# A change to a kernel

A Trainium2 kernel in raw Bass. Each change is traced through the code before it is run; then its result is given, and at the end why.

## The kernel

This version passes the check below. Parts that the changes do not touch are left out, as marked.

~~~python
import math
from contextlib import ExitStack
import concourse.bass as bass
from concourse import mybir
class Plan:
    def __init__(self):
        self.steps = {"pe": [], "act": [], "dve": [], "pool": [], "sp": []}
        self.reached = {}
        self.sems = {}
        self.waited = {}
    def add(self, lane, name, issue):
        assert name not in self.reached, name
        self.steps[lane].append((issue, True))
        self.reached[name] = (self.sems[lane], sum(marks for _, marks in self.steps[lane]))
    def load(self, name, stream, count, issue):
        assert name not in self.reached, name
        sem, total = self.sems[stream]
        total += 16 * count
        self.sems[stream] = (sem, total)
        self.steps["sp"].append((lambda e, s=sem: issue(e, s), False))
        self.reached[name] = (sem, total)
    def need(self, engine, *names):
        for name in names:
            sem, count = self.reached[name]
            key = (id(engine), id(sem))
            if self.waited.get(key, 0) < count:
                engine.wait_ge(sem, count)
                self.waited[key] = count
    def run(self, lane, engine):
        for issue, marks in self.steps[lane]:
# ... lines 31 to 33 left out
def attention_and_mixture_kernel(nc, x, ctx_in, q_norm_w, k_norm_w, w_out, w_router, w_gate, w_up,
# ... lines 35 to 39 left out
    P = 128
    B, T, C = x.shape
    KVW = ctx_in.shape[2]
    D = rope_cos.shape[1]
    HALF = D // 2
    KV = KVW // D
    G = C // D // KV
    TT = T // P
    NT = B * TT
    KC = C // P
    NC = B * KV
    NH = NC * G
    NE = w_router.shape[1]
# ... lines 53 to 64 left out
    VS = PARTS + 2
# ... lines 66 to 68 left out
    LEAD = 6
    BASE = [sum(T - P * j for j in range(k)) for k in range(TT)]
    PW = sum(T - P * k for k in range(TT))
    XW = BASE[2]
    YW = PW - XW
    plan = Plan()
    need, add = plan.need, plan.add
    common = ExitStack()
    with common:
        def sb_in(stack):
            return lambda name, shape, dt=F32: stack.enter_context(nc.sbuf_tensor(name, shape, dt))
        sb = sb_in(common)
        x1 = sb("x1", [P, NT, C])
        raw = sb("raw", [P, KC, 2 * I])
# ... lines 83 to 92 left out
        sb = sb_in(att_mem)
        cos_t = sb("cos_t", [P, TT, D])
        sin_t = sb("sin_t", [P, TT, D])
        ident16 = sb("ident16", [P, P], BF16)
        mask_kq = sb("mask_kq", [P, P], BF16)
        mask_qk = sb("mask_qk", [P, T])
# ... lines 99 to 105 stand in the diff
        ssk = sb("ssk", [P, 2, TT])
        sc = sb("sc", [P, 2, 8, TT])
# ... lines 108 to 114 stand in the diff
        k_st = sb("k_st", [ROWS, KR, T], F32R)
        vp = sb("vp", [P, 2, TT, KV, VS], BF16)
        vr = sb("vr", [P, TT, KVW])
        mx = sb("mx", [P, 2, TT, G])
        mhl = sb("mhl", [P, 2, TT, 2 * G], F32R)
        m_t = sb("m_t", [2 * G, T], F32R)
        p32 = sb("p32", [P, 2, PW])
        p_h = sb("p_h", [P, 2, PW], F16)
        p_l = sb("p_l", [P, 2, PW], F16)
        osb = sb("osb", [P, 2, G, TT, VS])
        rinv = sb("rinv", [P, 2, G, TT])
        att = sb("att", [P, TT, P])
        o_h = sb("o_h", [P, KV, T], F32R)
        o_l = sb("o_l", [P, KV, T], F32R)
        wo_h = sb("wo_h", [P, KC, C], F32R)
        wo_l = sb("wo_l", [P, KC, C], F32R)
        att_mem.close()
        ffn_mem = ExitStack()
        sb = sb_in(ffn_mem)
        t_h = sb("t_h", [P, KC, NT * P], F32R)
        t_l = sb("t_l", [P, KC, NT * P], F32R)
        macc = sb("macc", [P, NT, I])
        w_h = sb("w_h", [P, 2, KC, 2 * I], F32R)
        w_l = sb("w_l", [P, 2, KC, 2 * I], F32R)
# ... lines 139 to 142 left out
        wt = sb("wt", [P, NT, NK])
# ... lines 144 to 148 left out
        wd_h = sb("wd_h", [P, I // P, C], F32R)
        wd_l = sb("wd_l", [P, I // P, C], F32R)
        first_mem = ExitStack()
        sb = sb_in(first_mem)
        rt_w = sb("rt_w", [P, KC, 2 * NE], F32R)
        xn = sb("xn", [P, 2, C])
# ... lines 155 to 164 left out
        sb = sb_in(last_mem)
        ws_h = sb("ws_h", [P, NS * I // P, C], F32R)
        ws_l = sb("ws_l", [P, NS * I // P, C], F32R)
# ... lines 168 to 177 left out
        y_bank = [bank[4], bank[5]]
        def sem(name):
            return common.enter_context(nc.semaphore(name))
# ... lines 181 to 190 stand in the diff
                e.memset(mask_qk[:], 0.0)
                e.memset(ident[:], 0.0)
                e.memset(ident16[:], 0.0)
# ... lines 194 to 196 left out
            def shapes(e):
                need(e, "zeroed")
                for m in (ident, ident16):
                    e.affine_select(out=m[:], in_=m[:], compare_op=ALU.not_equal, fill=1.0, base=0,
                                    pattern=[[-1, P]], channel_multiplier=1)
                e.affine_select(out=mask_kq[:], in_=mask_kq[:], compare_op=ALU.is_ge, fill=NEG,
                                base=0, pattern=[[1, P]], channel_multiplier=-1)
                tri = mask_qk[:, T - P:T]
                return e.affine_select(out=tri, in_=tri, compare_op=ALU.is_ge, fill=NEG,
# ... lines 206 to 218 left out
            def after_ones(e):
                need(e, "ones")
                return e.memset(half_neg, -0.5)
# ... lines 222 to 247 stand in the diff
            e.dma_start(cos_t[:], rope_cos.rearrange("(t p) d -> p t d", p=P)).then_inc(s, 16)
            e.dma_start(sin_t[:], rope_sin.rearrange("(t p) d -> p t d", p=P)).then_inc(s, 16)
            e.dma_start(wk_b[:], k_norm_w.partition_broadcast(P)).then_inc(s, 16)
            e.dma_start(wq_b[:], q_norm_w.partition_broadcast(P)).then_inc(s, 16)
        def key_scale(b):
            r = b % 2
            for t in range(TT):
                def ssq(e, t=t):
                    need(e, ("ctx", b))
                    if b >= 2:
                        need(e, ("k_eps", b - 2))
                    if b >= 1:
# ... lines 260 to 266 stand in the diff
                if b >= 2:
                    need(e, ("k_tables", b - 2))
                return e.tensor_scalar(k_eps, ssk[:, r, :], EPS, None, ALU.add)
            add("pool", ("k_eps", b), eps)
            def power(e):
                need(e, ("k_eps", b))
                return e.tensor_tensor(r_k, k_eps, half_neg[:, 0:TT], ALU.pow)
            add("pool", ("k_pow", b), power)
            scaled_tables(b, "k", 1, r_k, ("k_pow", b), ("rope", b - 2, 0))
        def query_scale(b):
            r = b % 2
# ... lines 278 to 298 stand in the diff
                need(e, ("agg", b, TT - 1), "consts")
                if b >= 2:
                    need(e, ("q_tables", b - 2))
# ... lines 302 to 307 left out
            def sq1(e):
                need(e, ("pow_b", b))
                return e.tensor_tensor(v1, var, r_ln, ALU.mult)
            add("pool", ("sq1", b), sq1)
            def sq2(e):
                need(e, ("sq1", b))
                return e.tensor_tensor(v2, v1, r_ln, ALU.mult)
            add("pool", ("sq2", b), sq2)
            def eps2(e):
                need(e, ("sq2", b))
                return e.tensor_scalar(v1, v2, EPS, None, ALU.add)
            add("pool", ("eps2", b), eps2)
            def pow_q(e):
                need(e, ("eps2", b))
                return e.tensor_tensor(s_rms, v1, half_neg[:, 0:TT], ALU.pow)
# ... lines 323 to 327 left out
            scaled_tables(b, "q", 0, s_q, ("scale_q", b), ("rope", b - 2, KV))
# ... lines 329 to 335 left out
                                           scale.unsqueeze(2).broadcast_to([P, TT, D]), ALU.mult)
                return last
            add("pool", (name + "_tables", b), tables)
# ... lines 339 to 352 stand in the diff
                else:
                    need(e, ("center", b, TT - 1), "tables_in")
                if prev >= 0:
                    need(e, ("rope", pb, pi))
                return e.tensor_tensor(rw_b[:, q], src, wb, ALU.mult)
            add("pool", ("rope_w", b, i), weigh)
            def cosine(e):
                need(e, ("rope_w", b, i), ("k_tables" if i == 0 else "q_tables", b))
                if prev >= 0:
# ... lines 362 to 382 stand in the diff
            n = len(m_items) - 1
            return m_bank[n % 2], (m_items[n - 2] if n >= 2 else None)
        def turn_in(b, i):
            n = b * (KV + 1) + i
            q = n % 2
            dst, before = take_m_bank(("turned_l", b, i))
            def turn(e):
                need(e, ("rope", b, i), "masks")
                if before:
                    need(e, before)
                for t in range(TT):
                    last = e.transpose(dst[:, t * P:(t + 1) * P], r1_b[:, q, t, :], ident[:])
                return last
            add("pe", ("turn", b, i), turn)
            def split_h(e):
                need(e, ("turn", b, i))
# ... lines 399 to 402 left out
            def split_l(e):
                need(e, ("turned_h", b, i))
# ... lines 405 to 411 stand in the diff
                    def stack_k(e, s, j=j, c=c):
                        need(e, ("turned_l", b, i))
                        if c >= KR:
                            need(e, ("pass_b", (c - KR) * G + G - 1))
                        for row, part in ((0, turned_h), (D, turned_l), (2 * D, turned_h)):
                            e.dma_start(f32(k_st[row:row + D, c % KR, :]),
                                        f32(part[j * D:(j + 1) * D, q, :])).then_inc(s, 16)
                    plan.load(("k_st", c), f"k{c % KR}", 3, stack_k)
            else:
                c = b * KV + i - 1
                def stack_q(e, s):
                    need(e, ("turned_l", b, i))
                    if c >= QR:
                        need(e, ("pass_b", (c - QR) * G + G - 1))
                    for j in range(G):
                        for row, part in ((0, turned_h), (D, turned_h), (2 * D, turned_l)):
                            e.dma_start(f32(q_st[row:row + D, c % QR, j, :]),
                                        f32(part[j * D:(j + 1) * D, q, :])).then_inc(s, 16)
                plan.load(("q_st", c), f"q{c % QR}", 3 * G, stack_q)
            stacked = [("k_st", b * KV + j) for j in range(KV)] if i == 0 else [("q_st", b * KV + i - 1)]
            aliases[("stacked", n)] = stacked
        def values(b):
            r = b % 2
            part = lambda k: vp[:, r, :, :, k * D:(k + 1) * D]
            heads = lambda ap: ap.rearrange("p t (h d) -> p t h d", d=D)
            def v1(e):
                need(e, ("ctx", b))
# ... lines 439 to 457 stand in the diff
            def scores(e):
                need(e, ("k_st", c), ("q_st", c))
                if i >= 2:
                    need(e, ("max", (i - 2) // TT, (i - 2) % TT))
                w = max((t + 1) * P, 2 * P)
                return e.matmul(a_bank[i % 2][:, 0:w], q_st[0:MAXROW, c % QR, j, t * P:(t + 1) * P],
                                k_st[0:MAXROW, c % KR, 0:w], start=True, stop=True)
            add("pe", ("pass_a", n, t), scores)
        def row_max(n, t):
            c, j = n // G, n % G
            s, width = a_bank[(n * TT + t) % 2], (t + 1) * P
            def largest(e):
                need(e, ("pass_a", n, t), "masks")
                if c >= 2 and j == 0 and t == 0:
                    need(e, ("m_lo", c - 2))
# ... lines 473 to 492 stand in the diff
                    need(e, before)
                for t in range(TT):
                    last = e.transpose(dst[0:2 * G, t * P:(t + 1) * P], f32(mhl[:, r, t, :]), ident[:])
                return last
            add("pe", ("m_turn", c), m_turn)
            def m_out(e):
                need(e, ("m_turn", c))
                if c >= 1:
                    need(e, ("m_rows", c - 1))
                return e.activation(m_t[:], dst[0:2 * G, :], ACT.Copy)
            add("act", ("m_t", c), m_out)
            def rows(e, s):
                need(e, ("m_t", c))
                if c >= QR:
                    need(e, ("pass_b", (c - QR) * G + G - 1))
                for k in range(2):
                    e.dma_start(f32(q_st[MAXROW + k:MAXROW + k + 1, c % QR, :, :]),
                                f32(m_t[k * G:(k + 1) * G, :])).then_inc(s, 16)
            plan.load(("m_rows", c), f"m{r}", 2, rows)
        def pass_b(n):
            c, j, r = n // G, n % G, n % 2
            def tile_scores(e, k, out_ap, q0, mask_at):
                e.matmul(out_ap, k_st[:, c % KR, k * P:(k + 1) * P], q_st[:, c % QR, j, q0:T],
                         start=True, stop=True)
                return e.matmul(mask_at, ident16[:], mask_kq[:], start=False, stop=True,
                                skip_group_check=True)
            def scores_x(e):
                need(e, ("m_rows", c), "masks", "ones")
                if n >= 1:
                    need(e, ("exp_x16", n - 1))
                for k in range(2):
                    last = tile_scores(e, k, pair[:, BASE[k]:BASE[k] + T - k * P], k * P,
                                       pair[:, BASE[k]:BASE[k] + P])
                return last
            add("pe", ("pass_bx", n), scores_x)
            def scores_y(e):
                if n >= 1:
                    need(e, ("exp_y16", n - 1))
                tile_scores(e, 3, b_bank[:, P:3 * P], 2 * P, b_bank[:, 2 * P:3 * P])
                return tile_scores(e, 2, b_bank[:, 0:2 * P], 2 * P, b_bank[:, 0:P])
            add("pe", ("pass_b", n), scores_y)
            for name, src, at, width in (("x", pair, 0, XW), ("y", b_bank, XW, YW)):
                def exp32(e, name=name, src=src, at=at, width=width):
                    need(e, ("pass_bx" if name == "x" else "pass_b", n), "zeroed")
                    if n >= 2:
                        need(e, (f"p_l{name}", n - 2))
                    return e.activation(p32[:, r, at:at + width], src[:, 0:width], ACT.Exp,
                                        bias=log256, scale=SCALE)
                add("act", (f"exp_{name}32", n), exp32)
                def exp16(e, name=name, src=src, at=at, width=width):
                    if n >= 2:
                        need(e, ("pv", n - 2))
                    return e.activation(p_h[:, r, at:at + width], src[:, 0:width], ACT.Exp,
                                        bias=log256, scale=SCALE)
                add("act", (f"exp_{name}16", n), exp16)
        def low_part(n, name):
            r = n % 2
            cols = slice(0, XW) if name == "x" else slice(XW, PW)
            def low(e):
                need(e, (f"exp_{name}16", n))
# ... lines 553 to 559 stand in the diff
            def pv(e):
                need(e, ("p_ly", n), ("v3", b))
                if n >= 1:
                    need(e, ("osb", n - 1))
                for t in range(TT):
                    for k in range(t + 1):
                        for m, p in enumerate((p_h, p_l)):
                            at = BASE[k] + (t - k) * P
                            last = e.matmul(v_bank[:, t * VS:t * VS + VS - 1], p[:, r, at:at + P],
                                            vp[:, b % 2, k, kv, 0:VS - 1],
                                            start=(k == 0 and m == 0), stop=(k == t and m == 1))
                return last
            add("pe", ("pv", n), pv)
            def evacuate(e):
                need(e, ("pv", n))
                if c >= 2 and j == 0:
                    need(e, ("norm", c - 2))
                src = v_bank[:, 0:TT * VS].rearrange("p (t v) -> p t v", v=VS)[:, :, 0:VS - 1]
                return e.activation(osb[:, c % 2, j, :, 0:VS - 1], src, ACT.Copy)
            add("act", ("osb", n), evacuate)
        def combine(c):
            r, kv = c % 2, c % KV
            b = c // KV
            part = lambda k: osb[:, r, :, :, k * D:(k + 1) * D]
            dst = att[:].rearrange("p t (h d) -> p h t d", d=D)
            def inverse(e):
                need(e, ("osb", c * G + G - 1))
# ... lines 587 to 593 stand in the diff
            add("pool", ("add12", c), add12)
            def add3(e):
                need(e, ("add12", c))
                return e.tensor_tensor(part(0), part(0), part(2), ALU.add)
            add("pool", ("add3", c), add3)
            def norm(e):
                need(e, ("add3", c), ("rinv", c))
                if c >= 1:
                    need(e, ("o_turn", c - 1))
                return e.tensor_tensor(dst, part(0), rinv[:, r].unsqueeze(3).broadcast_to([P, G, TT, D]),
                                       ALU.mult)
            add("pool", ("norm", c), norm)
        def turn_out(c):
            r, kv, b = c % 2, c % KV, c // KV
            dst_m, before = take_m_bank(("o_l", c))
            def turn(e):
                need(e, ("norm", c), before)
# ... lines 611 to 613 left out
            add("pe", ("o_turn", c), turn)
            def split_h(e):
                need(e, ("o_turn", c))
                if b >= 1:
                    need(e, ("proj", b * TT - 1))
                return e.activation(o_h[:, kv, :], dst_m[:], ACT.Copy)
            add("act", ("o_h", c), split_h)
            def split_l(e):
                need(e, ("o_h", c))
# ... lines 623 to 629 stand in the diff
            def proj(e):
                need(e, ("o_l", b * KV + KV - 1), before, ("wo_l", KC - 1))
                for k in range(KC):
                    rows = slice(t * P, (t + 1) * P)
                    for m, (o, w) in enumerate(((o_h, wo_h), (o_h, wo_l), (o_l, wo_h))):
                        last = e.matmul(dst[:], o[:, k, rows], w[:, k, :], start=(k == 0 and m == 0),
                                        stop=(k == KC - 1 and m == 2))
# ... lines 637 to 651 stand in the diff
                    if before:
                        need(e, before)
                    for t in range(KC):
                        last = e.transpose(dst[:, t * P:(t + 1) * P], raw[:, t, k * P:(k + 1) * P],
                                           ident[:])
                    return last
                add("pe", ("wo_turn", k), turn)
                def split_h(e, k=k, dst=dst):
                    need(e, ("wo_turn", k))
                    return e.activation(wo_h[:, k, :], dst[:], ACT.Copy)
                add("act", ("wo_h", k), split_h)
# ... lines 663 to 674 stand in the diff
            add("dve", "amp_sq", square)
            def power(e):
                need(e, "amp_sq")
                return e.tensor_tensor(amp_s[:], amp[:, :, 0], amp[:, :, 1], ALU.add)
            add("dve", "amp_s", power)
            def total(e):
                need(e, "amp_s")
                return e.tensor_reduce(es[:, 1:2], amp_s[:], AX.X, ALU.add)
            add("dve", "amp_sum", total)
            def eps(e):
                need(e, "amp_sum")
                return e.tensor_scalar(es[:, 2:3], es[:, 1:2], EPS_FFN, None, ALU.add)
            add("dve", "amp_eps", eps)
            def inverse(e):
                need(e, "amp_eps")
                return e.reciprocal(es[:, 3:4], es[:, 2:3])
            add("dve", "amp_inv", inverse)
            def scaled(e):
                need(e, "amp_inv")
                return e.tensor_scalar(mixs[:], amp_s[:], es[:, 3:4], es[:, 0:1], ALU.mult, ALU.mult)
            add("dve", "mixs", scaled)
        attention_over = [("x1", NT - 1), ("proj", NT - 1), ("p_ly", NH - 1), ("norm", NC - 1),
                          ("osb", NH - 1), ("m_rows", NC - 1)]
        raw_uses = []
        def split_weights(name, source, dst_h, dst_l, slots, ready):
            for h in range(0, slots, 2):
                n = len(raw_uses)
                side = n % 2
                src = raw[:, 2 * side:2 * side + min(2, slots - h), :]
                def load(e, s, h=h, n=n, src=src):
                    need(e, ("wo_turn", KC - 1))
                    if n >= 2:
                        need(e, raw_uses[n - 2])
                    for dst, part in source(h, src):
                        e.dma_start(dst, part).then_inc(s, 16)
                plan.load((name, "raw", h), f"raw{side}", len(source(h, src)), load)
                for k in range(h, min(h + 2, slots)):
                    def split_h(e, k=k, h=h, src=src):
                        need(e, (name, "raw", h), *ready)
                        return e.activation(dst_h(k), src[:, k - h, :], ACT.Copy)
                    add("act", (name, "h", k), split_h)
                    def split_l(e, k=k, h=h, src=src):
                        need(e, (name, "h", k), *ready)
                        return e.tensor_tensor(dst_l(k), src[:, k - h, :], f32(dst_h(k)), ALU.subtract)
                    add("dve", (name, "l", k), split_l)
                raw_uses.append((name, "l", min(h + 1, slots - 1)))
        def chunk_weights(w):
# ... lines 722 to 725 left out
            ready = [("unit", w - 2, NT - 1)] if w >= 2 else attention_over
            split_weights(("w", w), source, lambda k: w_h[:, w % 2, k, :], lambda k: w_l[:, w % 2, k, :],
                          KC, ready)
        def router_weights():
            n = len(raw_uses)
            side = n % 2
            src = raw[:, 2 * side, :].rearrange("p (k n) -> p k n", n=NE)
            def load(e, s):
                if n >= 2:
                    need(e, raw_uses[n - 2])
                need(e, ("wo_turn", KC - 1))
                e.dma_start(src, w_router.rearrange("(k p) n -> p k n", p=P)).then_inc(s, 16)
            plan.load("rt_raw", f"raw{side}", 1, load)
            def split_h(e):
                need(e, "rt_raw", *attention_over)
                return e.activation(rt_w[:, :, 0:NE], src, ACT.Copy)
            add("act", "rt_h", split_h)
            def split_l(e):
                need(e, "rt_h")
                return e.tensor_tensor(rt_w[:, :, NE:2 * NE], src, f32(rt_w[:, :, 0:NE]), ALU.subtract)
            add("dve", "rt_l", split_l)
            raw_uses.append("rt_l")
        def down_weights():
            def source_of(m):
                return lambda h, dst: [(dst, m[h * P:(h + 2) * P, :].rearrange("(k p) n -> p k n", p=P))]
            split_weights("wd", source_of(w_down), lambda k: wd_h[:, k, :], lambda k: wd_l[:, k, :],
                          I // P, attention_over)
# ... lines 753 to 759 left out
        def normalize(g):
            r = g % 2
            def bn(e):
# ... lines 763 to 765 left out
            def agg(e):
# ... lines 767 to 781 left out
            def norm(e):
# ... lines 783 to 788 left out
        def turn_x(g):
            r = g % 2
            dst, before = take(f_items, f_bank, ("t_l", g))
            view = dst[:].rearrange("p (k n) -> p k n", n=P)
            cols = slice(g * P, (g + 1) * P)
            def turn(e):
# ... lines 795 to 805 left out
            def split_l(e):
# ... lines 807 to 809 left out
        def route(g):
            r = g % 2
            dst, before = take(y_items, y_bank, ("logits", g))
# ... lines 813 to 896 left out
        def mix_weights(g):
            r = g % 2
            dst, before = take(f_items, f_bank, ("cf_t", g))
            def turn(e):
# ... lines 901 to 922 left out
        def unit(w, g):
            n = len(g_items)
            r = n % 2
            dst, before = take(g_items, g_bank, ("gb", w, g))
# ... lines 927 to 946 left out
            def first(e):
# ... lines 948 to 976 left out
        def turn_down(g):
            r = g % 2
            blocks = [("m", k) for k in range(I // P)] + [("s", k) for k in range(NS * I // P)]
            for half in range(2):
                part = blocks[half * 3:half * 3 + 3]
                dst, before = take(f_items, f_bank, ("d_l", g, half))
                def turn(e, part=part, dst=dst, before=before):
                    need(e, ("gb", NW - 1, g), ("gb", NW - 2, g), ("acc", NK - 1, g))
                    if before:
                        need(e, before)
                    for i, (kind, k) in enumerate(part):
                        src = macc[:, g, k * P:(k + 1) * P] if kind == "m" else hs[:, r, k * P:(k + 1) * P]
                        last = e.transpose(dst[:, i * P:(i + 1) * P], src, ident[:])
                    return last
                name = ("d_turn", g) if half else ("d_turn0", g)
                add("pe", name, turn)
# ... lines 993 to 1000 left out
                def split_l(e, half=half, view=view, rows=rows):
# ... lines 1002 to 1005 left out
                add("dve", ("d_l", g, half), split_l)
        def down(g):
            r = g % 2
            dst, before = take(y_items, y_bank, ("done", g))
            weights = ([(wd_h[:, k, :], wd_l[:, k, :]) for k in range(I // P)]
                       + [(ws_h[:, k, :], ws_l[:, k, :]) for k in range(NS * I // P)])
            def mm(e):
                need(e, ("d_l", g, 1), ("d_l", g, 0), ("wd", "l", I // P - 1),
                     ("ws", "l", NS * I // P - 1), before)
# ... lines 1015 to 1020 left out
            def finish(e):
                need(e, ("down", g))
                return e.tensor_tensor(x1[:, g, :], x1[:, g, :], dst[:], ALU.add)
            add("dve", ("done", g), finish)
            def store(e, s):
                need(e, ("done", g))
                b, t = g // TT, g % TT
                e.dma_start(out[b, t * P:(t + 1) * P, :], x1[:, g, :]).then_inc(s, 16)
            plan.load(("stored", g), f"out{g % 2}", 1, store)
        aliases = {}
        plain_need = plan.need
        def need_with_aliases(engine, *names):
            for name in names:
# ... lines 1034 to 1102 stand in the diff
            if 0 <= tick + 4 < NT:
                normalize(tick + 4)
            if 0 <= tick + 3 < NT:
                turn_x(tick + 3)
            if 0 <= tick < NT:
                mix_weights(tick)
            if 0 <= tick + 2 < NT:
                route(tick + 2)
            if 0 <= tick < NT:
# ... lines 1112 to 1114 left out
        for w in range(1, NK):
            for g in range(NT):
# ... lines 1117 to 1122 left out
        for g in range(NT + 1):
            if g < NT:
# ... lines 1125 to 1131 left out
        def finish_all(e, s):
            need(e, ("stored", NT - 1), ("stored", NT - 2))
        plan.load("end", "out0", 0, finish_all)
        with nc.Block() as block:
            @block.sync
            def _(e):
                plan.run("sp", e)
            @block.gpsimd
            def _(e):
                plan.run("pool", e)
            @block.scalar
            def _(e):
                plan.run("act", e)
            @block.vector
            def _(e):
                plan.run("dve", e)
            @block.tensor
            def _(e):
                plan.run("pe", e)
# ... lines 1151 to 1161 left out
def kernel(**inputs):
# ... lines 1163 to 1169 left out
    for name, a in given + [("rope_cos", cos), ("rope_sin", sin)]:
        arrays[f"in_{name}"] = a
        args.append(nc.dram_tensor(f"in_{name}", a.shape, mybir.dt.from_np(a.dtype),
                                   kind="ExternalInput").ap())
    shape = given[0][1].shape
    args.append(nc.dram_tensor("out", shape, mybir.dt.float32, kind="ExternalOutput").ap())
# ... lines 1176 to 1178 left out
~~~

## The check

Each version is built for the chip and then run in the instruction-level simulator with its race detector on. The run must end, and the outputs must be finite and agree with the reference within bounds. A version can fail by a data race, a semaphore race, a deadlock, NaN or inf, wrong values, a read of memory that it has not written, or a refusal by the build. The simulator fills memory that was never written with NaN and refuses most reads of bytes that still belong to an earlier tile. The race detector takes semaphore waits and drains, with what follows from them, as order. Queue order serves between TensorE's matmuls and transposes, except in the row-tile case below; on another engine it does not order a compute instruction's write after an earlier compute instruction's read, whatever the distance. It also counts as data races, when nothing orders them, two engines on one PSUM bank and 32-partition quadrant, reads included; two matmuls from different row tiles of one tiling mode into one bank and quadrant; and two Pool instructions in which different Q7 cores both read or both write the same 16 partitions, the cores being counted from each operand's start partition. A wait on an engine's compute instruction covers its earlier compute instructions. Most reads of SBUF or PSUM bytes last written under another tensor's name are refused, padding included.

## Change 1, to the kernel above

~~~diff
--- before.py
+++ after.py
@@ -99,7 +99,7 @@
         junk = sb("junk", [P, TT, KVW], BF16)
         wq_b = sb("wq_b", [P, C])
         wk_b = sb("wk_b", [P, KVW])
-        xc = sb("xc", [P, 2, TT, C])
+        xc = sb("xc", [P, TT, C])
         ct = sb("ct", [P, 2, TT, KVW])
         stats = sb("stats", [P, 2, TT, 6])
         mv = sb("mv", [P, 2, TT, 2])
@@ -108,7 +108,7 @@
         csq = sb("csq", [P, 2, 2, 2, TT, D])
         rw_b = sb("rw_b", [P, 2, TT, P])
         r1_b = sb("r1_b", [P, 2, TT, P])
-        r2_b = sb("r2_b", [P, TT, P])
+        r2_b = sb("r2_b", [P, 2, TT, P])
         turned_h = sb("turned_h", [P, 2, T], F32R)
         turned_l = sb("turned_l", [P, 2, T], F32R)
         q_st = sb("q_st", [ROWS, QR, G, T], F32R)
@@ -181,10 +181,16 @@
         for lane in plan.steps:
             plan.sems[lane] = sem(f"{lane}_done")
         for stream in (["consts", "wo", "amps", "router", "out0", "out1", "raw0", "raw1", "m0", "m1"]
-                       + [f"x{t}" for t in range(TT)] + ["x_b1", "c_b0", "c_b1"]
+                       + [f"x{t}" for t in range(TT)] + [f"x_b{b}" for b in range(1, B)] + ["c_b0", "c_b1"]
                        + [f"q{i}" for i in range(QR)] + [f"k{i}" for i in range(KR)]):
             plan.sems[stream] = (sem(f"{stream}_landed"), 0)
         f32 = lambda ap: ap.bitcast(F32)
+        queue = []
+        def fill(name, issue):
+            queue.append((name, issue))
+        def fill_gap(steps=1):
+            for _ in range(min(steps, len(queue))):
+                add("dve", *queue.pop(0))
         def constants():
             def masks(e):
                 e.memset(log256, PBIAS)
@@ -222,26 +228,24 @@
             add("pool", "consts", after_ones)
         def load_batch(b, what):
             r = b % 2
-            def tile_of_x(t):
-                def go(e, s):
-                    e.dma_start(xc[:, r, t, :], x[b, t * P:(t + 1) * P, :]).then_inc(s, 16)
-                return go
             def load_ctx(e, s):
                 if b >= 2:
                     need(e, ("v3", b - 2), ("rope_w", b - 2, 0))
                 e.dma_start(ct[:, r], ctx_in[b].rearrange("(t p) n -> p t n", p=P)).then_inc(s, 16)
             def load_x(e, s):
-                if b >= 2:
-                    need(e, ("x1", (b - 2) * TT + TT - 1))
-                e.dma_start(xc[:, r], x[b].rearrange("(t p) n -> p t n", p=P)).then_inc(s, 16)
+                e.dma_start(x1[:, b * TT:(b + 1) * TT, :],
+                            x[b].rearrange("(t p) n -> p t n", p=P)).then_inc(s, 16)
+            def tile_of_x(t):
+                def go(e, s):
+                    e.dma_start(x1[:, t, :], x[b, t * P:(t + 1) * P, :]).then_inc(s, 16)
+                return go
             if what == "ctx":
                 plan.load(("ctx", b), f"c_b{r}", 1, load_ctx)
             elif b == 0:
                 for t in range(TT):
                     plan.load(("x", b, t), f"x{t}", 1, tile_of_x(t))
             else:
-                stream = "x_b1" if r else "x0"
-                plan.load(("x", b, 0), stream, 1, load_x)
+                plan.load(("x", b, 0), f"x_b{b}", 1, load_x)
                 for t in range(1, TT):
                     plan.reached[("x", b, t)] = plan.reached[("x", b, 0)]
         def load_constants(e, s):
@@ -260,7 +264,7 @@
                         need(e, ("ssq", b - 1, t))
                     return e.tensor_tensor_reduce(junk[:, t, :], ct[:, r, t, :], ct[:, r, t, :],
                                                   1.0 / KVW, 0.0, ALU.mult, ALU.add, ssk[:, r, t:t + 1])
-                add("dve", ("ssq", b, t), ssq)
+                fill(("ssq", b, t), ssq)
             k_eps, r_k = sc[:, r, 1, :], sc[:, r, 3, :]
             def eps(e):
                 need(e, ("ssq", b, TT - 1), "consts")
@@ -278,21 +282,23 @@
             for t in range(TT):
                 def bn(e, t=t):
                     need(e, ("x", b, t))
-                    return e.bn_stats(stats[:, r, t, :], xc[:, r, t, :])
-                add("dve", ("bn", b, t), bn)
+                    return e.bn_stats(stats[:, r, t, :], x1[:, b * TT + t, :])
+                fill(("bn", b, t), bn)
             for t in range(TT):
                 def agg(e, t=t):
                     need(e, ("bn", b, t))
                     if b >= 2 and t == 0:
                         need(e, ("eps2", b - 2))
                     return e.bn_aggr(mv[:, r, t, :], stats[:, r, t, :])
-                add("dve", ("agg", b, t), agg)
+                fill(("agg", b, t), agg)
             for t in range(TT):
                 def center(e, t=t):
                     need(e, ("agg", b, t))
-                    return e.tensor_scalar(xc[:, r, t, :], xc[:, r, t, :], mv[:, r, t, 0:1], None,
+                    if b >= 1:
+                        need(e, ("rope_w", b - 1, KV))
+                    return e.tensor_scalar(xc[:, t, :], x1[:, b * TT + t, :], mv[:, r, t, 0:1], None,
                                            ALU.subtract)
-                add("dve", ("center", b, t), center)
+                fill(("center", b, t), center)
             var = mv[:, r, :, 1]
             v_eps, r_ln, v1, v2, s_rms, s_q = (sc[:, r, i, :] for i in (0, 2, 4, 5, 6, 7))
             def eps1(e):
@@ -339,14 +345,13 @@
         def rope(b, i):
             r, n = b % 2, b * (KV + 1) + i
             q = n % 2
-            src = ct[:, r] if i == 0 else xc[:, r, :, (i - 1) * P:i * P]
+            src = ct[:, r] if i == 0 else xc[:, :, (i - 1) * P:i * P]
             w = wk_b[:] if i == 0 else wq_b[:, (i - 1) * P:i * P]
             cs, sn = csq[:, r, 1 if i == 0 else 0, 0], csq[:, r, 1 if i == 0 else 0, 1]
             wb = w.unsqueeze(1).broadcast_to([P, TT, P])
             heads = lambda ap: ap.rearrange("p t (h d) -> p t h d", d=D)
             prev = n - 2
             pb, pi = prev // (KV + 1), prev % (KV + 1)
-            lb, li = (n - 1) // (KV + 1), (n - 1) % (KV + 1)
             def weigh(e):
                 if i == 0:
                     need(e, ("ctx", b), "tables_in")
@@ -362,21 +367,23 @@
                     need(e, ("turn", pb, pi))
                 return e.tensor_tensor(heads(r1_b[:, q]), heads(rw_b[:, q]),
                                        cs.unsqueeze(2).broadcast_to([P, TT, P // D, D]), ALU.mult)
-            add("dve", ("rope_c", b, i), cosine)
             def sine(e):
                 need(e, ("rope_w", b, i), ("k_tables" if i == 0 else "q_tables", b))
-                if n >= 1:
-                    need(e, ("rope", lb, li))
+                if prev >= 0:
+                    need(e, ("rope", pb, pi))
                 for lo, hi in ((0, HALF), (HALF, 0)):
                     last = e.tensor_tensor(
-                        heads(r2_b[:])[:, :, :, lo:lo + HALF], heads(rw_b[:, q])[:, :, :, hi:hi + HALF],
+                        heads(r2_b[:, q])[:, :, :, lo:lo + HALF], heads(rw_b[:, q])[:, :, :, hi:hi + HALF],
                         sn[:, :, lo:lo + HALF].unsqueeze(2).broadcast_to([P, TT, P // D, HALF]), ALU.mult)
                 return last
             add("pool", ("rope_s", b, i), sine)
             def total(e):
                 need(e, ("rope_c", b, i), ("rope_s", b, i))
-                return e.tensor_tensor(r1_b[:, q], r1_b[:, q], r2_b[:], ALU.add)
-            add("dve", ("rope", b, i), total)
+                return e.tensor_tensor(r1_b[:, q], r1_b[:, q], r2_b[:, q], ALU.add)
+            def on_vector():
+                fill(("rope_c", b, i), cosine)
+                fill(("rope", b, i), total)
+            later[("rope", b, i)] = on_vector
         m_items = []
         def take_m_bank(reader):
             m_items.append(reader)
@@ -405,7 +412,7 @@
                 if n >= 2:
                     need(e, ("stacked", n - 2))
                 return e.tensor_tensor(turned_l[:, q, :], dst[:], f32(turned_h[:, q, :]), ALU.subtract)
-            add("dve", ("turned_l", b, i), split_l)
+            fill(("turned_l", b, i), split_l)
             if i == 0:
                 for j in range(KV):
                     c = b * KV + j
@@ -439,19 +446,19 @@
                 if b >= 2:
                     need(e, ("pv", (b - 1) * KV * G - 1))
                 return e.tensor_copy(part(0), heads(ct[:, r]))
-            add("dve", ("v1", b), v1)
+            fill(("v1", b), v1)
             def rest(e):
                 need(e, ("v1", b))
                 return e.tensor_tensor(heads(vr[:]), heads(ct[:, r]), part(0), ALU.subtract)
-            add("dve", ("vr", b), rest)
+            fill(("vr", b), rest)
             def v2(e):
                 need(e, ("vr", b))
                 return e.tensor_copy(part(1), heads(vr[:]))
-            add("dve", ("v2", b), v2)
+            fill(("v2", b), v2)
             def v3(e):
                 need(e, ("v2", b))
                 return e.tensor_tensor(part(2), heads(vr[:]), part(1), ALU.subtract)
-            add("dve", ("v3", b), v3)
+            fill(("v3", b), v3)
         def pass_a(n, t):
             c, j = n // G, n % G
             i = n * TT + t
@@ -473,20 +480,23 @@
                 return e.tensor_tensor_reduce(s[:, 0:width], s[:, 0:width], mask_qk[:, T - width:T],
                                               1.0, -3e38, ALU.add, ALU.max, mx[:, c % 2, t, j:j + 1])
             add("dve", ("max", n, t), largest)
-        def maxima(c):
+        def maxima(c, part):
             r = c % 2
             hi, lo = mhl[:, r, :, 0:G], mhl[:, r, :, G:2 * G]
-            dst, before = take_m_bank(("m_t", c))
             def m_hi(e):
                 need(e, ("max", c * G + G - 1, TT - 1))
                 if c >= 2:
                     need(e, ("m_turn", c - 2))
                 return e.tensor_scalar(hi, mx[:, r], -1.0, None, ALU.mult)
-            add("dve", ("m_hi", c), m_hi)
+            if part == "split":
+                add("dve", ("m_hi", c), m_hi)
             def m_lo(e):
                 need(e, ("m_hi", c))
                 return e.scalar_tensor_tensor(lo, mx[:, r], -1.0, f32(hi), ALU.mult, ALU.subtract)
-            add("dve", ("m_lo", c), m_lo)
+            if part == "split":
+                add("dve", ("m_lo", c), m_lo)
+                return
+            dst, before = take_m_bank(("m_t", c))
             def m_turn(e):
                 need(e, ("m_lo", c), "masks")
                 if before:
@@ -553,7 +563,7 @@
                 if n >= 2:
                     need(e, ("pv", n - 2))
                 return e.tensor_tensor(p_l[:, r, cols], p32[:, r, cols], p_h[:, r, cols], ALU.subtract)
-            add("dve", (f"p_l{name}", n), low)
+            add("dve" if name == "x" else "pool", (f"p_l{name}", n), low)
         def value_product(n):
             c, j, r = n // G, n % G, n % 2
             b, kv = c // KV, c % KV
@@ -587,7 +597,7 @@
                 if c >= 2:
                     need(e, ("norm", c - 2))
                 return e.reciprocal(rinv[:, r], osb[:, r, :, :, PARTS])
-            add("dve", ("rinv", c), inverse)
+            fill(("rinv", c), inverse)
             def add12(e):
                 need(e, ("osb", c * G + G - 1))
                 return e.tensor_tensor(part(0), part(0), part(1), ALU.add)
@@ -623,7 +633,7 @@
                 if b >= 1:
                     need(e, ("proj", b * TT - 1))
                 return e.tensor_tensor(o_l[:, kv, :], dst_m[:], f32(o_h[:, kv, :]), ALU.subtract)
-            add("dve", ("o_l", c), split_l)
+            fill(("o_l", c), split_l)
         def project(g):
             b, t = g // TT, g % TT
             dst, before = take_m_bank(("x1", g))
@@ -637,15 +647,16 @@
                 return last
             add("pe", ("proj", g), proj)
             def residual(e):
-                need(e, ("proj", g))
-                return e.scalar_tensor_tensor(x1[:, g, :], dst[:], mv[:, b % 2, t, 0:1],
-                                              xc[:, b % 2, t, :], ALU.add, ALU.add)
-            add("dve", ("x1", g), residual)
-        def output_weights():
+                need(e, ("proj", g), ("center", b, t))
+                return e.tensor_tensor(x1[:, g, :], x1[:, g, :], dst[:], ALU.add)
+            fill(("x1", g), residual)
+        def output_weights(what):
             def load(e, s):
                 e.dma_start(raw[:], w_out.rearrange("(t p) n -> p t n", p=P)).then_inc(s, 16)
-            plan.load("wo_raw", "wo", 1, load)
-            for k in range(KC):
+            if what == "load":
+                plan.load("wo_raw", "wo", 1, load)
+                return
+            for k in (what,):
                 dst, before = take_m_bank(("wo_l", k))
                 def turn(e, k=k, dst=dst, before=before):
                     need(e, "wo_raw", "masks")
@@ -663,12 +674,14 @@
                 def split_l(e, k=k, dst=dst):
                     need(e, ("wo_h", k))
                     return e.tensor_tensor(wo_l[:, k, :], dst[:], f32(wo_h[:, k, :]), ALU.subtract)
-                add("dve", ("wo_l", k), split_l)
-        def mixture_table():
+                fill(("wo_l", k), split_l)
+        def mixture_table(what):
             def load(e, s):
                 e.dma_start(amp[:], amplitudes).then_inc(s, 16)
                 e.dma_start(es[:, 0:1], expert_scale.rearrange("(e o) -> e o", o=1)).then_inc(s, 16)
-            plan.load("amps", "amps", 2, load)
+            if what == "load":
+                plan.load("amps", "amps", 2, load)
+                return
             def square(e):
                 need(e, "amps")
                 return e.tensor_tensor(amp[:], amp[:], amp[:], ALU.mult)
@@ -1034,69 +1047,71 @@
                 for real in aliases.get(name, [name]):
                     plain_need(engine, real)
         need = need_with_aliases
+        later = {}
         constants()
         load_batch(0, "ctx")
         load_batch(0, "x")
         plan.load("tables_in", "consts", 4, load_constants)
-        output_weights()
-        mixture_table()
         load_batch(1, "ctx")
         load_batch(1, "x")
-        for n in range(-15, NH + 14):
+        mixture_table("load")
+        output_weights("load")
+        for n in range(-16, NH + 14):
+            ahead, behind = 0 <= n + LEAD < NH, 0 <= n - 1 < NH
+            if 0 <= n < NH:
+                pass_b(n)
+            if 0 <= n - 2 < NH:
+                value_product(n - 2)
+            for c in range(NC):
+                if n == c * G - 2:
+                    maxima(c, "turn")
+            if behind:
+                low_part(n - 1, "x")
+                low_part(n - 1, "y")
+            for t in range(TT):
+                if ahead:
+                    pass_a(n + LEAD, t)
+                    row_max(n + LEAD, t)
+                fill_gap(1 + (len(queue) > 8) if ahead or behind else len(queue))
+            for c in range(NC):
+                if n == c * G - 3:
+                    maxima(c, "split")
             for b in range(B):
                 first = b * KV * G
-                if b >= 2 and n == first - 15:
+                if b >= 2 and n == first - 20:
                     load_batch(b, "ctx")
-                if b >= 2 and n == first - 10:
                     load_batch(b, "x")
+                if n == first - 16:
+                    key_scale(b)
+                if n == first - 15:
+                    query_scale(b)
+                    rope(b, 0)
                 if n == first - 14:
-                    key_scale(b)
+                    later[("rope", b, 0)]()
+                    values(b)
                 if n == first - 13:
-                    rope(b, 0)
-                if n == first - 12:
                     turn_in(b, 0)
-                    values(b)
-                if n == first - 9:
-                    query_scale(b)
             for c in range(NC):
                 b, i = c // KV, c % KV + 1
-                late = 1 if i == 1 else 0
-                if n == c * G - 10 + late:
+                if n == c * G - 12:
                     rope(b, i)
-                if n == c * G - 9 + late:
+                if n == c * G - 11:
+                    later[("rope", b, i)]()
+                if n == c * G - 9:
                     turn_in(b, i)
             for c in range(NC):
-                if n == c * G - 2:
-                    maxima(c)
-            if 0 <= n < NH:
-                pass_b(n)
-            ahead, behind = 0 <= n + LEAD < NH, 0 <= n - 1 < NH
-            if ahead:
-                for t in (0, 1):
-                    pass_a(n + LEAD, t)
-                row_max(n + LEAD, 0)
-            if behind:
-                low_part(n - 1, "x")
-            if 0 <= n - 2 < NH:
-                value_product(n - 2)
-            if ahead:
-                for t in (2, 3):
-                    pass_a(n + LEAD, t)
-                row_max(n + LEAD, 1)
-                row_max(n + LEAD, 2)
-            if behind:
-                low_part(n - 1, "y")
-            if ahead:
-                row_max(n + LEAD, 3)
-            for c in range(NC):
-                if n == c * G + 6:
+                if n == c * G + 5:
                     combine(c)
-                if n == c * G + 8:
+                if n == c * G + 7:
                     turn_out(c)
-            for b in range(B):
-                for t in range(TT):
-                    if n == (b + 1) * KV * G + 5 + t // 2:
-                        project(b * TT + t)
+            for g in range(NT):
+                if n == (g // TT + 1) * KV * G + 4 + g % TT:
+                    project(g)
+            if n == -4:
+                mixture_table("compute")
+            if 0 <= n < KC:
+                output_weights(n)
+        fill_gap(len(queue))
         chunk_weights(0)
         router_weights()
         for tick in range(-4, NT):
~~~

### Trace

1. Hunks in order.
- `xc` loses its two-deep ring; `r2_b` gains one.
- Streams become `x_b{b}`, one per batch. A Python list `queue` with `fill` and `fill_gap` defers DVE instructions.
- x is loaded into `x1`; `bn` and `center` read `x1`, and `center` writes the single `xc`, guarded by `("rope_w", b - 1, KV)`.
- `ssq`, `bn`, `agg`, `center`, rope's `cosine` and `total`, `turned_l`, `v1` to `v3`, `rinv`, `o_l`, `x1` and `wo_l` go through `fill`.
- `maxima` is split in two calls; `p_ly` moves from DVE to Pool.
- `residual` adds in place to `x1`; `output_weights` and `mixture_table` are split.
- The main loop is reordered.

2. Shapes. `src = ct[:, r]` against `[P, TT, P]` makes KVW 128, and G·D is also 128 (`att` is `[P, TT, P]`, viewed as heads of D). So G = KV, and C = KV·128. The old loop handles t 0 to 3, so TT = 4. Likely KV = G = 4 with C = 512: `first = b * KV * G` = 16b. B is set by the inputs, which are not printed.

3. Space and `xc`. `xc` falls from 16 KiB to 8 KiB per partition and `r2_b` grows from 2 KiB to 4 KiB, so space shrinks. `center(b)` overwrites `xc` while `rope_w(b-1, KV)` may still read it: `need(e, ("rope_w", b - 1, KV))` closes that, since Pool's earlier rope_w instructions are covered too.

4. `x1`. Each batch has its own rows and its own semaphore, so the loads need no guard. `residual` waits on `("center", b, t)`, which follows `x` landing, and adds the uncentered x, which equals the old centered value plus mean. This closes.

5. `r2_b[:, q]` is written by `rope_s` after `("rope", pb, pi)`, prev being n - 2, the last reader of that slot. Closed.

6. `p_ly` on Pool. Operands are SBUF, so Pool may read and write them. `pv` still has `need(e, ("p_ly", n), ("v3", b))`. Before, p_ly followed p_lx on DVE, so one wait covered both. Now p_lx is on another engine. Who orders `pv(m)` after `p_lx(m)`? In iteration m + 1, DVE has `low_part(m, "x")`, then `row_max(m + 7, 0)`; PE's `pass_a(m + 7, 2)` waits on that maximum and precedes `pv(m)` in iteration m + 2. That covers the steady state.

7. The tail has no such cover: `ahead` is false from n = NH - 6. For m = NH - 6, p_lx enters DVE in iteration NH - 5 and pv enters PE in iteration NH - 4. `exp_x32(NH - 4)` waits on p_lx(NH - 6), but pv waits only for `osb(NH - 7)`, whose ACT predecessors reach `exp_x32(NH - 5)`, hence p_lx(NH - 7). The latest `norm` on Pool (c = NC - 3) waits on a `rinv` popped in iteration NH - 6, too early. Nothing printed orders this pair: a data race on the x columns of `p_l`, if the run gets that far.

8. Does it get that far? Deferred DVE work can now sit behind DVE work that depends on it. The candidate is `rinv(c)`: `norm(c)` on Pool needs `("rinv", c)`, and Pool now also carries `p_ly`, which `pv` needs. `combine(c)` runs at the end of iteration n = 4c + 5. Pool then reaches `p_ly(n)`, issued in iteration n + 1, only after norm(c). `pv(n)` is on PE in iteration n + 2, before `pass_a(n + 8, 0)`; `row_max(n + 8, 0)` on DVE waits for that. So `rinv(c)` must be popped within iteration n + 1, otherwise a cycle forms.

9. Batch 1, small trips. At n = 1 `query_scale(1)` fills 12, but no `combine` runs before n = 5. By hand the queue at the end of n = 5 holds one leftover, two rope items and rinv(0), 4 in all; iteration 6 pops 4. It closes here, exactly.

10. Batch 2, first = 32.
- End of n = 16: `key_scale(2)` fills 4 `ssq`; iteration 17 pops at least these.
- End of n = 17 (first - 15): `query_scale(2)` fills 4 bn, 4 agg and 4 center, 12 items. `n == c * G - 11` with c = 7 fills rope_c and rope, 2 more. Then `n == c * G + 5` with c = 3 calls `combine(3)`, filling rinv(3) in place 15.
- Iteration 18: `fill_gap(1 + (len(queue) > 8) ...)` sees 15, 13, 11, 9 and pops 2 each time, 8 in all. Seven remain, rinv(3) last.

11. Does the cycle close?
- DVE iteration 19: low x(18), then `row_max(25, 0)`, then the first pop. rinv(3) is behind `row_max(25, 0)`.
- `row_max(25, 0)` waits `pass_a(25, 0)`, on PE behind `pv(17)`.
- `pv(17)` waits `p_ly(17)`, on Pool behind `norm(3)`.
- `norm(3)` waits `rinv(3)`.

The Trainium skill's GPSIMD page says every Q7 pops one broadcast instruction queue, and the lane's wait in norm stalls Pool before `p_ly(17)` is issued. PE's matmuls start in program order by the tensor page. No instruction can step round the loop. This is a certain deadlock on every schedule if B is at least 3.

12. Is B at least 3? It is not printed. The old loop has `if b >= 2 and n == first - 10: load_batch(b, "x")`, tuned apart from the ctx load, and the new code replaces the reuse of `x0` by streams up to B - 1 and moves later loads to `first - 20`. That handling would be idle with B = 2. It points to more batches, without proving it.

13. Remaining places. `turned_l` for c = 7: filled at n = 19, needed by pass_a(28) at n = 22. The build itself only records waits, since `need` runs after all names are registered, so no missing name appears. `maxima`: the split at 4c - 3 precedes the turn at 4c - 2, and row_max of the head's last tile was issued in iteration 4c - 3 before it. Closed.

14. Ranking. The Pool/DVE/PE cycle at iterations 17 to 19 stops the kernel long before the tail, where the unordered `p_lx` read lies. With B = 2 only the race would remain. The forecast is a deadlock, with the data race as the alternative.

Verdict before the run: it deadlocks (chance of passing: 4 in 100).

### Result

The version deadlocked.

~~~text
DeadlockException: Deadlock detected!
simulate(): machine quiescent with 37 timeline(s) still parked — deadlock:
  core 0 I-122: parked on SemWait { wait: SyncWait { sync_type: semaphore, id: 101, ant_name: Some("act_done"), wait_mode: sem_ge_imm, wait_value: Some(21), wait_reg: None }, receive_overhead_ns: 0 }
  core 0 I-1424: parked on SemWait { wait: SyncWait { sync_type: semaphore, id: 100, ant_name: Some("pe_done"), wait_mode: sem_ge_imm, wait_value: Some(47), wait_reg: None }, receive_overhead_ns: 4 }
  core 0 I-3017: parked on SemWait { wait: SyncWait { sync_type: semaphore, id: 100, ant_name: Some("pe_done"), wait_mode: sem_ge_imm, wait_value: Some(48), wait_reg: None }, receive_overhead_ns: 7 }
[cut]
~~~

## Trying a fix

By recount, `act_done` 21 is `("m_t", 1)`, awaited likely by the sync lane's `m_rows`; `pe_done` 47 is `m_turn(1)`, awaited by ACT; 48 is `pass_a(8, 0)`, awaited by DVE's `row_max(8, 0)`. The rest is cut. `m_turn(1)` needs `("wo_l", 0)`, the reader two bank items back. The new `fill` queues it behind four `ssq`; iteration 1 pops only those, so it lands behind `row_max(8, 0)`, whose matmul follows `m_turn(1)`. Bank readers must be issued before their successors, so `take_m_bank` flushes through them. Draining every iteration bounds other fills, including `rinv(3)`. `turn_in(b, 0)` returns to `first - 12`, since its key loads may stall `q_st` (likely, as `KR` is left out). `pv` also gains the missing `p_lx` wait.

~~~diff
--- before.py
+++ after.py
@@ -389,5 +389,8 @@
             m_items.append(reader)
             n = len(m_items) - 1
-            return m_bank[n % 2], (m_items[n - 2] if n >= 2 else None)
+            before = m_items[n - 2] if n >= 2 else None
+            while before in [name for name, _ in queue]:
+                fill_gap()
+            return m_bank[n % 2], before
         def turn_in(b, i):
             n = b * (KV + 1) + i
@@ -569,5 +572,5 @@
             b, kv = c // KV, c % KV
             def pv(e):
-                need(e, ("p_ly", n), ("v3", b))
+                need(e, ("p_lx", n), ("p_ly", n), ("v3", b))
                 if n >= 1:
                     need(e, ("osb", n - 1))
@@ -1073,5 +1076,5 @@
                     pass_a(n + LEAD, t)
                     row_max(n + LEAD, t)
-                fill_gap(1 + (len(queue) > 8) if ahead or behind else len(queue))
+                fill_gap(-(-len(queue) // (TT - t)))
             for c in range(NC):
                 if n == c * G - 3:
@@ -1090,5 +1093,5 @@
                     later[("rope", b, 0)]()
                     values(b)
-                if n == first - 13:
+                if n == first - 12:
                     turn_in(b, 0)
             for c in range(NC):
~~~

`wo_l(0)` is now popped in iteration 1, before `row_max(8, 0)`; `rinv(3)` is popped in iteration 18, before `row_max(25, 0)`. The flush also serves `proj(4b - 1)`, whose bank reader `turned_l` may be queued in the same iteration. Popped work waits only on instructions already placed, apart from `o_l`, whose projection follows safely. Buffers do not grow. The main risk is a race or bank reuse in left-out lines that the deadlock hid, so a pass is likely but not sure. Chance of passing: 77 in 100.

The patched version passed the check.

The run confirms that the four hunks together free the loop; it was not run on a chip. In the patched order the drain pops `wo_l(0)` in iteration 1, so the flush finds nothing to pop at `m_turn(1)`. By the printed code the flush alone would also break this cycle (not run). The change's queue is kept, though draining it every iteration gives up the capped pop rate. The exception made above for `o_l` is not needed: `o_l(4b)` is filled in iteration 16b + 7 and popped in the next one, when `proj(4b-1)` is already placed. The drain, the `p_lx` wait and the move to `first - 12` were not tested alone; the last rested on a guess at the left-out `KR`. `norm` behind a queued `rinv` has no flush and rests on the drain alone.

## Why change 1 failed

An instruction in a queue orders nothing until it is emitted. The rule follows from in-order lanes: an instruction must not stand on its own engine behind one that depends on it, directly or through another engine. Before the change, `output_weights()` ran ahead of the loop and added every `wo_l` directly, so each bank's reader was on DVE before the next turn. The semaphore cycle would hang a chip too (not run).

The trace in hindsight. The outcome was right, but through a different cycle. Step 8 named the kind of fault, deferred DVE work behind its own dependants, and picked `rinv`.

Step 13, on `maxima`: "Closed" is false; `m_turn(1)` also waits for `wo_l(0)`, still queued. Step 14: "The Pool/DVE/PE cycle at iterations 17 to 19 stops the kernel" is false; it stops at n = 2. Step 14: "With B = 2 only the race would remain" is false; the n = 2 cycle needs only batch 1.

Recounted, steps 9 to 11 hold: 4, 15, then 7 left, so the `rinv(3)` cycle is real if B is at least 3 (not run). Step 12 guessed B. The `p_lx` race of step 7 was not run. The patched version has neither fault: the full drain pops `rinv(3)` in iteration 18, and `pv` waits on `("p_lx", n)`.

To carry over. When instructions move into a deferred queue, count for each one whether it is popped before any instruction on its own engine that depends, through another engine, on it. Include waits reached through a bank rotation such as `take_m_bank`.
